# A change to a kernel

A Trainium2 kernel in Tile. Each change is traced through the code before it is run; then its result is given, and at the end why.

## The inputs

From the reference program:

~~~python
kernel_name = 'mk_gnn_resnorm_d1_gnn_160_9e9229'
def setup_inputs(seed: int = 0):
    np.random.seed(seed)
    _w = jnp.asarray
    def _rec_inputs():
        import jax
        import jax.numpy as jnp
        _gk = jax.random.key(seed)
        x = -1.686e-05 + 1 * jax.random.normal(jax.random.fold_in(_gk, 1), (50000, 160), jnp.float32)
        _s = jax.random.randint(jax.random.fold_in(_gk, 2), (800000,), 0, 50000, jnp.int32)
        _d = jax.random.randint(jax.random.fold_in(_gk, 3), (800000,), 0, 50000, jnp.int32)
        _loop = jnp.arange(50000, dtype=jnp.int32)
        src = jnp.concatenate([_s, _d, _loop])
        dst = jnp.concatenate([_d, _s, _loop])
        _o = jnp.argsort(dst, stable=True)
        src = src[_o]
        dst = dst[_o]
        edge_attr_4 = (-0.000107899 + 1.00008 * jax.random.normal(jax.random.fold_in(_gk, 11), (1650000, 4), jnp.float32))
        return x, src, dst, edge_attr_4
    x, src, dst, edge_attr_4 = _rec_inputs()
    def _L0_gnn_setup():
        import jax, jax.numpy as jnp
        import numpy as np
        N, E = (50000, 800000)
        MUL0, MUL1 = (64, 32)
        D = MUL0 + 3 * MUL1
        INV3 = float(1.0 / np.sqrt(3.0))
        INV6 = float(1.0 / np.sqrt(6.0))
        C0 = float(1.0 / np.sqrt(MUL0 + MUL1))
        C1 = float(np.sqrt(3.0 / (MUL0 + 2 * MUL1)))
        LIN_S = float(1.0 / np.sqrt(MUL0))
        LIN_V = float(1.0 / np.sqrt(MUL1))
        key = jax.random.key(seed)
        ks = jax.random.split(key, 10)
        x = jax.random.normal(ks[0], (N, D), dtype=jnp.float32)
        sh = jax.random.normal(ks[1], (E, 4), dtype=jnp.float32)
        edge_index = jax.random.randint(ks[2], (2, E), 0, N, dtype=jnp.int64)
        W1 = jax.random.normal(ks[3], (MUL0, MUL0), dtype=jnp.float32)
        W2 = jax.random.normal(ks[4], (MUL1, MUL0), dtype=jnp.float32)
        W3 = jax.random.normal(ks[5], (MUL0, MUL1), dtype=jnp.float32)
        W4 = jax.random.normal(ks[6], (MUL1, MUL1), dtype=jnp.float32)
        W5 = jax.random.normal(ks[7], (MUL1, MUL1), dtype=jnp.float32)
        Ws = jax.random.normal(ks[8], (MUL0, MUL0), dtype=jnp.float32)
        Wv = jax.random.normal(ks[9], (MUL1, MUL1), dtype=jnp.float32)
        return {'x': x, 'sh': sh, 'W1': W1, 'W2': W2, 'W3': W3, 'W4': W4, 'W5': W5, 'Ws': Ws, 'Wv': Wv, 'edge_index': edge_index}
    _L0_gnn_all = _L0_gnn_setup()
    _L0_gnn_in = {k: v for k, v in _L0_gnn_all.items() if k in ('W1', 'W2', 'W3', 'W4', 'W5', 'Ws', 'Wv', )}
    del _L0_gnn_all
    return {
        "x": x,
        "src": src,
        "dst": dst,
        "edge_attr_4": edge_attr_4,
        "L0_gnn_W1": _L0_gnn_in["W1"],
        "L0_gnn_W2": _L0_gnn_in["W2"],
        "L0_gnn_W3": _L0_gnn_in["W3"],
        "L0_gnn_W4": _L0_gnn_in["W4"],
        "L0_gnn_W5": _L0_gnn_in["W5"],
        "L0_gnn_Ws": _L0_gnn_in["Ws"],
        "L0_gnn_Wv": _L0_gnn_in["Wv"],
    }
~~~

## The kernel

This version passes the check below. Parts that the changes do not touch are left out, as marked.

~~~python
import math
from collections import deque
from contextlib import ExitStack
from functools import partial
import concourse.bass as bass
import concourse.tile as tile
from concourse import mybir
from concourse._compat import with_exitstack
from concourse.bass import ds
from concourse.masks import make_identity
F32 = mybir.dt.float32
I32 = mybir.dt.int32
BF16 = mybir.dt.bfloat16
U8 = mybir.dt.uint8
AF = mybir.ActivationFunctionType
ALU = mybir.AluOpType
AX = mybir.AxisListType
ET = mybir.EngineType
PSUM = bass.MemoryType.PSUM
LANDED = mybir.DependencyInfo(mybir.DependencyClass.Sync, mybir.DependencyReason.DATA)
P = 128
MUL0, MUL1 = 64, 32
D = MUL0 + 3 * MUL1
NK = 4
EPS = 1e-5
HALF = 0.5
# ... lines 27 to 30 left out
LIN_S = 1.0 / math.sqrt(MUL0)
LIN_V = 1.0 / math.sqrt(MUL1)
W = 32
QG = P // W
FB = P // NK
ND = D // FB
PG = 2
SG = 20
HEAD = 100
BP = 2
SB = 4
RP = 128
RS = 16
WR = 64
WS = 48
KM = WS - 1
REST = 15
ASK, OWN, QS, RUN = 8, 16, 8, 2
LEAD = 3
def plan(n_nodes, n_edges):
    nblk = 125
    assert n_nodes % nblk == 0
    assert W == FB
    nb = n_nodes // nblk
    again = 9
    per_unit = P * n_nodes / n_edges
    group = max(g for g in range(1, 17)
                if g == 1 or (g + 0.2) * per_unit + 1 + 5 * math.sqrt(g * per_unit * per_unit / P) <= W)
    head = math.ceil(min(HEAD, n_edges / (group * P)) / SG) * SG
    eh = head * group * P
    row = group * P * 3 // 2 + math.floor(per_unit * group * 3 / 2 * (1 - n_nodes / n_edges))
    assert row * n_nodes / n_edges + 5 * math.sqrt(row * n_nodes / n_edges / 16) < KM
    far = math.ceil(6 * math.sqrt(n_edges) / 2 * n_nodes / n_edges) + 2
    rows = math.ceil((n_edges - eh) / row) + 2
    ngroups = math.ceil((n_edges - n_nodes + eh * n_nodes / n_edges + far) / (group * P))
    assert eh + (rows - 1) * row - n_nodes + eh * n_nodes / n_edges - far >= ngroups * group * P
    units = P * math.ceil(max(math.ceil(n_edges / P) + again - 1, math.ceil((eh + rows * row + 1) / P)) / P)
    return nblk, nb, again, group, units, ngroups, row, head, rows, far
@with_exitstack
def tile_gnn_resnorm(ctx: ExitStack, tc: tile.TileContext, x, src, dst, attr, W1, W2, W3, W4, W5, Ws, Wv, out, n_edges):
    nc = tc.nc
    N = x.shape[0]
    NBLK, NB, GA, G, NU, NG, L, NH, NR, FAR = plan(N, n_edges)
    EH = NH * G * P
    degree = n_edges / N
    const = ctx.enter_context(tc.tile_pool(name="const", bufs=1))
    dram = ctx.enter_context(tc.tile_pool(name="dram", bufs=1, space=bass.MemoryType.DRAM))
    ident = const.tile([P, P], F32, name="ident")
    make_identity(nc, ident)
    eps_t = const.tile([P, 1], F32, name="eps_t")
    nc.gpsimd.memset(eps_t, EPS * HALF * HALF)
    slots = const.tile([P, P], F32, name="slots")
    nc.gpsimd.iota(slots, pattern=[[1, P]], base=0, channel_multiplier=0, allow_small_or_imprecise_dtypes=True)
    BWk = const.tile([P, ND, D], F32, name="BWk")
    more = const.tile([1, 2], I32, name="more")
    BVd = dram.tile([D, NK * D], F32, name="BVd")
# ... lines 87 to 89 left out
    def weights(wp, psum):
        BS = wp.tile([MUL0, NK, D], F32, name="BS")
        BV = wp.tile([MUL1, 3, NK, D], F32, name="BV")
# ... lines 93 to 95 left out
        for name, w in (("W1", W1), ("W2", W2), ("W3", W3), ("W4", W4), ("W5", W5), ("Ws", Ws), ("Wv", Wv)):
            wsb[name] = wp.tile(list(w.shape), F32, name=name)
            nc.scalar.dma_start(wsb[name], w)
        def product(a, b):
            ra, ca = wsb[a].shape
            cb = wsb[b].shape[1]
            pt = psum.tile([ca, ra], F32, name="pt", tag="misc")
            nc.tensor.transpose(pt, wsb[a], ident[:ra, :ra])
            at = wp.tile([ca, ra], F32, name=f"{a}T")
            nc.vector.tensor_copy(at, pt)
            pp = psum.tile([ra, cb], F32, name="pp", tag="misc")
            nc.tensor.matmul(pp, at, wsb[b], start=True, stop=True)
            return pp
        def vec(rows, i):
            return rows[:, MUL0:D].rearrange("p (w i) -> p w i", i=3)[:, :, i]
        pp = product("W1", "Ws")
# ... lines 112 to 130 left out
    def norm1(pool, ph, xt, n, m):
        y = pool.tile([P, BP, D], F32, name="y")
        nc.vector.scalar_tensor_tensor(y[:n, :m], ph, 0.0, xt, op0=ALU.max, op1=ALU.add)
        mv = pool.tile([P, BP, 2], F32, name="mv")
        for i in range(m):
            st = pool.tile([P, 6], F32, name="st")
            nc.vector.bn_stats(st[:n], y[:n, i])
            nc.vector.bn_aggr(mv[:n, i], st[:n])
        return y, mv
    def norm2(pool, mv, n, m):
        rstd = pool.tile([P, BP], F32, name="rstd")
        nc.scalar.activation(rstd[:n, :m], mv[:n, :m, 1], AF.Sqrt, bias=eps_t[:n])
        return rstd
    def norm3(o, y, mv, rstd, n, m):
        nc.vector.reciprocal(rstd[:n, :m], rstd[:n, :m])
        for i in range(m):
            nc.vector.tensor_scalar(o[:n, i], y[:n, i], mv[:n, i, 0:1], rstd[:n, i:i + 1],
                                    op0=ALU.subtract, op1=ALU.mult)
        return o
    def near(g):
        p = g * G * P
        return p / degree if p <= EH else EH / degree + (p - EH) / (degree - 1)
    nblocks = math.ceil(N / P)
    S = SB * P
    cuts = sorted({0, NH, NG} | {round(i * NG / 10 / SG) * SG for i in range(10)})
    parts = list(zip(cuts, cuts[1:]))
    offs = []
    for g0, g1 in parts:
        t = min((near(g) / N for g in range(g0, g1 + 1)), key=lambda t: abs(t - 0.5))
        offs.append(math.ceil(5 * math.sqrt(n_edges * max(0, t * (1 - t))) / (degree - 1) + 10))
    NSC = math.ceil(NG / SG)
    part_of = [next(i for i, (g0, g1) in enumerate(parts) if g0 <= s * SG < g1) for s in range(NSC)]
    off_of = [offs[i] for i in part_of]
    low = [max(math.floor(near(g)) - off_of[g // SG] - 1, 0) for g in range(NG)]
    low = [min(low[g:g + 2 * SG]) for g in range(NG)]
    high = [min(math.ceil(near(g)) + off_of[g // SG] + 1, N - 1) for g in range(NG)]
    seg_of = [n // S for n in low]
    NSEG = seg_of[-1] + 1
    assert seg_of == sorted(seg_of) and set(seg_of) == set(range(NSEG)) and NSEG * S >= nblocks * P
    TW = max(h - k * S for h, k in zip(high, seg_of)) + W
    first_of = [seg_of.index(k) for k in range(NSEG)]
    last_of = [max(g for g in range(NG) if low[g] < (b + 1) * P) for b in range(nblocks)]
    with tc.tile_pool(name="once", bufs=1) as once, tc.tile_pool(name="raw", bufs=2) as rawp, \
            tc.tile_pool(name="idx", bufs=2) as idxp, tc.tile_pool(name="rows", bufs=4) as rowp, \
            tc.tile_pool(name="hot", bufs=1) as hotp, tc.tile_pool(name="ops", bufs=3) as op, \
            tc.tile_pool(name="sums", bufs=2) as sump, tc.tile_pool(name="ring", bufs=2) as ringp, tc.tile_pool(name="node", bufs=2) as np_, \
            tc.tile_pool(name="ahead", bufs=3) as aheadp, tc.tile_pool(name="outs", bufs=2) as outp, \
            tc.tile_pool(name="psC", bufs=1, space=PSUM) as psC, tc.tile_pool(name="psK", bufs=2, space=PSUM) as psK, \
            tc.tile_pool(name="psP", bufs=1, space=PSUM) as psP, tc.tile_pool(name="psA", bufs=2, space=PSUM) as psA, \
            tc.tile_pool(name="psM", bufs=2, space=PSUM) as psM, ExitStack() as later_pools:
        spotp, ownp = (later_pools.enter_context(tc.tile_pool(name=name, bufs=bufs))
                       for name, bufs in (("spot", 3), ("own", 1)))
        extremes = once.tile([P, 2, NSC], F32, name="extremes")
        count_ = once.tile([1, SG], F32, name="count")
        nc.gpsimd.iota(count_, pattern=[[1, SG]], base=0, channel_multiplier=0, allow_small_or_imprecise_dtypes=True)
        dev = once.tile([1, SG], F32, name="dev")
        nc.vector.memset(dev, 0.0)
        bank = psC.tile([P, 4, P], F32, name="bank")
        slotsP = bank[:, 0, :]
        nc.vector.tensor_copy(slotsP, slots)
        shareP, sumP = bank[:, 3, 64:64 + NK], bank[:, 3, 96:96 + SB * P // W]
        dq = nc.sync
        per = SG // PG
        begun, soon = [], []
        def load(s):
            g0 = s * SG
            ng = min(NG, g0 + SG) - g0
            u0, f0 = (g0 * G, g0) if s + 1 < NSC else ((g0 + ng) * G - P, g0 + ng - W)
            at = (g0 * G - u0, g0 - f0, ng)
            def fetch(to, what, c):
                rows = what.rearrange("(u i q) -> i u q", u=P // RUN, i=NK)
                dq.dma_start(to.rearrange("p (b r) q -> p b (r q)", r=RUN), rows)
            def fetch_first(to, what, c):
                firsts = what.rearrange("(g q) -> g q", g=W)[:, 0:1]
                with nc.allow_non_contiguous_dma(reason="one number of each group"):
                    dq.dma_start(to, firsts.unsqueeze(0).to_broadcast([NK, W, 1]))
            if g0 >= NH:
                C = 2 + NK
                if s * SG > NH:
                    f0 = g0 + ng - W
                    at = (at[0], g0 - f0, ng)
                p0, q0 = u0 * P - EH, f0 * G * P - EH
                r6 = rawp.tile([P, NK * W * C], F32, name="r6").rearrange("p (b e c) -> p b e c", b=NK, c=C)
                fd = rawp.tile([P, 1], F32, name="fd")
                fetch_first(fd, edges[0, q0 * C + 1:(q0 + W * G * P) * C + 1], C)
                fetch(r6.rearrange("p b e c -> p b (e c)"), edges[0, p0 * C:(p0 + P * P) * C], C)
                return s, at, None, None, fd, r6[:, :, :, 0:2].rearrange("p b e c -> p c b e"), r6[:, :, :, 2:]
            e, f = slice(u0 * P, (u0 + P) * P), slice(f0 * G * P, (f0 + W) * G * P)
            r6 = rawp.tile([P, NK * W * (2 + NK)], F32, name="r6")
            ri = r6[:, 0:2 * NK * W].bitcast(I32).rearrange("p (t b e) -> p t b e", t=2, b=NK)
            ra = r6[:, 2 * NK * W:].rearrange("p (b e k) -> p b e k", b=NK, k=NK)
            fi = rawp.tile([P, 1], I32, name="fi")
            fetch(ri[:, 0], src1[e].rearrange("e o -> (e o)"), 1)
            fetch(ri[:, 1], dst1[e].rearrange("e o -> (e o)"), 1)
            fetch_first(fi, dst1[f].rearrange("e o -> (e o)"), 1)
            fetch(ra.rearrange("p b e k -> p b (e k)"), attr[e].rearrange("e k -> (e k)"), NK)
            return s, at, ri, fi, None, None, ra
        def cast(loaded):
            s, at, ri, fi, fd, ef, af = loaded
            if ri is not None:
                ef = rawp.tile([P, 2, NK, W], F32, name="rf")
                fd = rawp.tile([P, 1], F32, name="ff")
                if s:
                    nc.scalar.copy(fd, fi)
                    begun.append(nc.scalar.copy(ef, ri))
                else:
                    begun.append(nc.vector.tensor_copy(ef[:, 0], ri[:, 0]))
                    soon.append((ef, ri, fd, fi))
            return s, at, fd, ef, af
        spot_of, spots_of, ring = {}, {}, {}
        def aim(s, ng, baseB):
# ... lines 242 to 244 left out
            center = idxp.tile([1, SG], I32, name="center")
            nc.vector.tensor_scalar(center, count_, each, near(g0) + (gs.start - g0) * each, op0=ALU.mult, op1=ALU.add)
            to = idxp.tile([1, SG], F32, name="to")
            nc.vector.scalar_tensor_tensor(to[:, :ng], center[:, :ng], float(-off), baseB[0:1, :ng], op0=ALU.add, op1=ALU.max)
            nc.vector.scalar_tensor_tensor(to[:, :ng], center[:, :ng], float(off), to[:, :ng], op0=ALU.add, op1=ALU.min)
            off_ = idxp.tile([1, SG], F32, name="off_")
            nc.vector.tensor_tensor(off_[:, :ng], baseB[0:1, :ng], to[:, :ng], op=ALU.not_equal)
            nc.vector.tensor_tensor(dev[:, :ng], dev[:, :ng], off_[:, :ng], op=ALU.add)
            spot = spotp.tile([1, SG], I32, name="spot")
# ... lines 254 to 258 left out
        def find(g):
            if g not in spot_of:
                s, u = g // SG, g % SG
                n = min(math.ceil(SG / 2), SG - u, NG - g)
                _, v = nc.values_load_multi_w_load_instructions(
                    spots_of[s][0:1, u:u + n], engines=[ET.DVE], min_val=0, max_val=TW - W,
                    skip_runtime_bounds_check_because="held within bounds")
                for i in range(n):
                    k = seg_of[g + i]
                    spot_of[g + i] = nc.s_assert_within(v[i], low[g + i] - k * S, high[g + i] - k * S,
                                                        skip_runtime_bounds_check_because="held within bounds")
            return spot_of.pop(g)
        def place(cast_):
# ... lines 272 to 274 left out
            si = idxp.tile([P, P], I32, name="si")
            pi = bank[:, 1:3, :]
            def clip():
                return nc.vector.tensor_scalar(si[:, :n], pi[:, 0, us], 0.0, float(N - 1), op0=ALU.max, op1=ALU.min)
# ... lines 279 to 284 left out
            baseB = idxp.tile([P, W], F32, name="baseB")
# ... lines 286 to 289 left out
            yield 1
            part = slice(0 if s else 1, 2)
            nc.vector.transpose(pi[:, part].rearrange("p c (l b) -> p c b l", b=NK), ef[:, part])
            yield 1
            pk = psK.tile([P, NK, P], F32, name="pk")
            begun.append(nc.vector.transpose(pk.rearrange("p k (l b) -> p k b l", b=NK), af.rearrange("p b e k -> p k b e")))
            yield 1
            if s:
                clip()
            rel = idxp.tile([P, P], F32, name="rel")
            nc.vector.scalar_tensor_tensor(
                rel[:, :n].rearrange("p (g j) -> p g j", j=G), pi[:, 1, us].rearrange("p (g j) -> p g j", j=G),
                float(N - 1), base.unsqueeze(2).to_broadcast([P, ng, G]),
                op0=ALU.min, op1=ALU.subtract)
            nc.vector.tensor_reduce(extremes[:, 0, s:s + 1], rel[:, :n], axis=AX.X, op=ALU.min)
            begun.append(nc.vector.tensor_reduce(extremes[:, 1, s:s + 1], rel[:, :n], axis=AX.X, op=ALU.max))
            placed[s] = si, rel, pk[:, :, us]
        filled = [[tc.alloc_semaphore(f"filled{t}_{j}") for j in range(PG * G)] for t in range(4)]
        gathers = [[0] * (PG * G) for t in range(4)]
        begun_tiles = [0]
        def gather(s, placed, u, n):
            xg = rowp.tile([P, PG * G, D], F32, name="xg")
            rows = []
            t = begun_tiles[0] % 4
            begun_tiles[0] += 1
            for j in range(n):
                part = nc.gpsimd.indirect_dma_start(
                    out=xg[:, j, :], out_offset=None, in_=x,
                    in_offset=bass.IndirectOffsetOnAxis(ap=placed[0][:, u + j:u + j + 1], axis=0))
                gathers[t][j] += 1
                key = f"gather{begun_tiles[0]}_{j}"
                part.then_inc(filled[t][j], 16)
                tc.no_tile_sem_insts.add(part.ins.name)
                tc.add_to_no_dep_group(key, part.ins)
                rows.append((xg[:, j, :], filled[t][j], 16 * gathers[t][j], key))
            return rows
        idle, sent = [], []
        def lands(i):
            if idle:
                tc.add_manual_dep(idle.pop().ins, i.ins.name, LANDED)
        def spread(placed, u, n):
            si, rel, pk = placed
            hot = hotp.tile([P, PG * G, W], F32, name="hot")
            idle[:] = [nc.vector.tensor_tensor(hot[:, :n], slotsP[:, 0:W].unsqueeze(1).to_broadcast([P, n, W]),
                                    rel[:, u:u + n].unsqueeze(2).to_broadcast([P, n, W]), op=ALU.is_equal)]
            ha = op.tile([P, PG * G, NK, W], F32, name="ha")
            nc.vector.tensor_tensor(ha[:, :n], hot[:, :n].unsqueeze(2).to_broadcast([P, n, NK, W]),
                                    pk[:, :, u:u + n].rearrange("p k u -> p u k").unsqueeze(3)
                                    .to_broadcast([P, n, NK, W]), op=ALU.mult)
            return ha
        written = {"misc": [], "ps": []}
        def fresh(kind):
            written[kind].append([])
        def wrote(kind, ins):
            ws = written[kind]
            for old in ws[-3] if len(ws) > 2 else []:
                tc.declare_no_dep(ins.ins, old, reason="its reader has waited for it")
            ws[-1].append(ins.ins)
            return ins
        def group_sums(p, rows, ha):
            ps = psA.tile([P, PG, D], F32, name="ps")
            fresh("ps")
            for j, (xr, sem, count, key) in enumerate(rows):
                mm = nc.tensor.matmul(ps[:, j // G, :], ha[:, j].rearrange("p k w -> p (k w)"), xr,
                                      start=j % G == 0, stop=j % G == G - 1)
                mm.wait_op(sem, count, "sem-ge")
                tc.declare_no_dep(mm.ins, group=key, reason="its own semaphore is waited for")
                tc.declare_fence(mm.ins, group=key)
                if j % G == 0:
                    wrote("ps", mm)
                else:
                    written["ps"][-1].append(mm.ins)
                yield ps
        def turn_sums(p, ps):
            s, g, ng = pairs[p]
            at = sump.tile([P, PG, ND, W], F32, name="sums")
            nc.vector.transpose(at[:, :ng], ps[:, :ng].rearrange("p g (b f) -> p g b f", f=FB))
            for i in range(ng):
                k = seg_of[g + i]
# ... lines 369 to 376 left out
        C = 2 + NK
        npacks = math.ceil(NR / RP)
        real = math.ceil((n_edges - EH) / L)
        LW = math.ceil(L / WR) * WR
        def row_start(r):
            lo, hi = (math.floor(r * L * (1 - 1 / degree)) - 2 * FAR - 2, math.ceil(r * L * (1 - 1 / degree)) + 2 * FAR + 2)
            return (max(lo, 0), hi if r else 0), (max(math.floor((EH + r * L) / degree) - FAR - 2, 0),
                                                  math.ceil((EH + r * L) / degree) + FAR + 2)
        edges = dram.tile([1, (row_start(NR - 1)[0][1] + L) * C], F32, name="edges")
        selves = dram.tile([1, (row_start(NR - 1)[1][1] + WS) * NK], F32, name="selves")
# ... lines 387 to 389 left out
        def row_table(tmp):
            NT = npacks * RP
            raw = tmp.tile([1, NT], I32, name="raw")
            at = tmp.tile([1, NT], F32, name="at")
            node = tmp.tile([1, NT], F32, name="node")
# ... lines 395 to 398 left out
            zeros = tmp.tile([P, nz * NK], F32, name="zeros")
# ... lines 400 to 421 left out
        def pack(c, follow):
# ... lines 423 to 427 left out
            def read():
                T["pri"] = pri = packp.tile([P, 2, L + 1], I32, name="pri")
                T["pra"] = pra = packp.tile([P, LW, NK], F32, name="pra")
                dq.dma_start(pri[:n, 0, :L], src1[e].rearrange("(r e) o -> r (e o)", e=L))
                dq.dma_start(pri[:n, 1, :L], dst1[e].rearrange("(r e) o -> r (e o)", e=L))
                dq.dma_start(pri[:n, 1, L:], dst1[e0 + L:e0 + L + n * L].rearrange("(r e) o -> r (e o)", e=L)[:, 0:1])
                dq.dma_start(pra[:n, :L].rearrange("r e k -> r (e k)"), attr[e].rearrange("(r e) k -> r (e k)", e=L))
            def begin():
                T["prow"] = rows = packp.tile([P, L + 1, C], F32, name="prow")
# ... lines 437 to 439 left out
                T["marks"] = psP.tile([P, 512], F32, name="marks")
                T["cum"] = packp.tile([P, L + 1], F32, name="cum")
                T["hit"] = packp.tile([P, L], F32, name="hit")
                T["mine"] = packp.tile([P, WR, NK], F32, name="mine")
# ... lines 444 to 448 left out
            def count(h, a, e):
                rows, m, cum, hit = T["prow"], T["marks"][:n], T["cum"], T["hit"][:, a:e]
                q = slice(0, e - a)
                nc.scalar.copy(m[:, q], T["pri"][:n, 0, a:e])
                nc.vector.tensor_tensor(hit[:n, q], m[:, q], rows[:n, a:e, 1], op=ALU.is_equal)
                nc.vector.tensor_tensor(m[:, q], m[:, q], rows[:n, a + 1:e + 1, 1], op=ALU.not_equal)
                nc.vector.tensor_tensor(m[:, q], m[:, q], hit[:n, q], op=ALU.mult)
                nc.vector.tensor_tensor_scan(cum[:n, a + 1:e + 1], m[:, q], limit[:n].to_broadcast([n, e - a]),
                                             cum[:n, a:a + 1], op0=ALU.add, op1=ALU.min)
            def mark(h, a, e):
                rows, m, cum, far = T["prow"], T["marks"][:n], T["cum"], T["far"]
                q = slice(0, e - a)
                nc.vector.scalar_tensor_tensor(m[:, q], cum[:n, a:e], float(KM), m[:, q], op0=ALU.is_lt, op1=ALU.mult)
                nc.vector.scalar_tensor_tensor(far[:n, a:e], m[:, q], 0.0, cum[:n, a + 1:e + 1],
                                               op0=ALU.is_equal, op1=ALU.mult)
                nc.vector.tensor_tensor(m[:, q], m[:, q], cum[:n, a + 1:e + 1], op=ALU.mult)
            def examine(h, a, e):
                rows, m, wk = T["prow"], T["marks"][:n], T["hit"][:, a:e]
                q = slice(0, e - a)
                col = slice(len(thirds) * c + h, len(thirds) * c + h + 1)
                nc.vector.scalar_tensor_tensor(wk[:n, q], rows[:n, a:e, 1], rows[:n, 0, 1:2], m[:, q],
                                               op0=ALU.subtract, op1=ALU.subtract)
                nc.vector.scalar_tensor_tensor(wk[:n, q], wk[:n, q], 1.0, m[:, q], op0=ALU.add, op1=ALU.mult)
                nc.vector.tensor_reduce(packed[:n, 0, col], wk[:n, q], axis=AX.X, op=ALU.min)
                nc.vector.tensor_reduce(packed[:n, 1, col], wk[:n, q], axis=AX.X, op=ALU.max)
            def aim(h, a, e):
                m, to = T["marks"][:n], T["hit"].bitcast(I32)[:n, a:e]
                q = slice(0, e - a)
                nc.vector.tensor_tensor(to, place_[:n, a:e], m[:, q], op=ALU.subtract)
                nc.vector.tensor_scalar(to, to, WR - 1, WR, op0=ALU.bitwise_and, op1=ALU.bitwise_or)
                nc.vector.scalar_tensor_tensor(to, m[:, q], 0.0, to, op0=ALU.is_gt, op1=ALU.mult)
            for h, (a, e_) in enumerate(thirds):
                steps += [partial(f, h, a, e_) for f in (count, mark, examine, aim)]
            def close():
                rows, cum = T["prow"], T["cum"]
                nc.vector.scalar_tensor_tensor(counts[:n, 0, c:c + 1], cum[:n, L:L + 1], rows[:n, 0, 1:2], rows[:n, L, 1:2],
                                               op0=ALU.add, op1=ALU.subtract)
                f = max(0, min(n, real - 1 - r0))
                if f:
                    nc.vector.tensor_copy(counts[:f, 1, c:c + 1], cum[:f, L:L + 1])
            steps.append(close)
            def shift(b, far, what, last):
                d = 1 << b
                less, m = T["less"], T["marks"]
                mi = m[:n].bitcast(I32)
                for a, e in thirds:
# ... lines 495 to 506 left out
                    yield
            def moves(far, what, all_):
                bits = KM.bit_length()
                for b in range(bits):
                    yield from shift(b, T[far].bitcast(I32), T[what], b == bits - 1 and not all_)
            def pick(a, e):
                m = T["marks"][:n, 0:e - a]
                nc.vector.tensor_scalar(m, T["hit"].bitcast(I32)[:n, a:e], float(WR), None, op0=ALU.is_equal)
                pra = T["pra"][:n, a:e]
                nc.vector.tensor_tensor(pra, pra, m.unsqueeze(2).to_broadcast([n, e - a, NK]), op=ALU.mult)
            def collect():
                nc.vector.tensor_reduce(T["mine"][:n], T["pra"][:n].rearrange("p (m w) k -> p w k m", w=WR),
                                        axis=AX.X, op=ALU.add)
# ... lines 520 to 524 left out
            steps += [None, None, follow, None]
            def store(head, j):
                m = len(range(j, n, RS))
                if not m:
# ... lines 529 to 535 left out
                for i in range(m):
# ... lines 537 to 541 left out
                    if r0 + p < real:
                        v = nc.s_assert_within(spot[ni + i], nlo * 4 * NK, nhi * 4 * NK,
                                               skip_runtime_bounds_check_because="held within bounds")
                        put(self_bytes, v, T["mine"][p:p + 1, :WS // 2 if head else WS, :])
            def put(mem, at, what):
                size = 4 * what.shape[1] * what.shape[2]
                dq.dma_start(mem[ds(at, size)].rearrange("(o f) -> o f", o=1),
                             what.bitcast(U8).rearrange("p e c -> p (e c)"))
            def stored():
                rows_stored[0] = r0 + n
# ... lines 552 to 554 left out
        def rows_of(b):
            nb = min(P, N - b * P)
            return nb, slice(b * P, b * P + nb)
        def together(b):
            bs = list(range(b // BP * BP, min(nblocks, b // BP * BP + BP)))
            return bs if all(rows_of(i)[0] == P for i in bs) else [b]
        def ahead(bs):
            nb = rows_of(bs[0])[0]
            n0, n1 = rows_of(bs[0])[1].start, rows_of(bs[-1])[1].stop
            xt = aheadp.tile([P, BP, D], F32, name="xt")
            return xt, dq.dma_start(xt[:nb, :len(bs)], x[n0:n1, :].rearrange("(n h) d -> n h d", h=len(bs)))
        def begin_segment(k):
            ring[k] = ringp.tile([P, ND, TW], F32, name="ring")
            own = own_blocks(k)
            end = min((own[-1] + 1) * P, nblocks * P) - k * S if own else 0
            nc.vector.memset(ring[k][:, :, end:], 0.0)
        def own_blocks(k):
            if min((k + 1) * S, N) <= row_start(0)[1][0]:
                return []
            return list(range(k * SB, min((k + 1) * SB, nblocks)))
        def ask_own(k, bs, got):
# ... lines 576 to 581 left out
            xr = ownp.tile([P, SB * P // W, D], F32, name="xr")
            sa = ownp.tile([P, SB * P // W, NK], F32, name="sa")
# ... lines 584 to 617 left out
        def block(bs, h, ph):
            nb = rows_of(bs[0])[0]
            k, c0 = bs[0] // SB, bs[0] % SB * P
            cols = slice(c0 + h, c0 + len(bs) * nb, len(bs))
            for i in range(ND):
                wrote("misc", nc.tensor.matmul(ph[:nb], ring[k][:, i, cols], BWk[:, i, :],
                                               start=i == 0, stop=i == ND - 1))
                yield 1
        pairs = [(s, g, min(PG, NG - g, (s + 1) * SG - g)) for s in range(NSC)
                 for g in range(s * SG, min(NG, (s + 1) * SG), PG)]
        ones = once.tile([P, P], F32, name="ones")
        nc.vector.memset(ones, 1.0)
        placed = {}
# ... lines 631 to 638 left out
        strayed = once.tile([P, 2], F32, name="strayed")
        nc.vector.memset(strayed, 0.0)
        spots = once.tile([1, 2 * npacks * RP], I32, name="spots")
        limit = once.tile([P, 1], F32, name="limit")
        nc.vector.memset(limit, float(KM))
        quarter = once.tile([P, NK], F32, name="quarter")
        of_k = once.tile([P, NK], F32, name="of_k")
        nc.gpsimd.iota(quarter, pattern=[[-W, NK]], base=0, channel_multiplier=1, allow_small_or_imprecise_dtypes=True)
        nc.vector.tensor_scalar(of_k, quarter, 0.0, None, op0=ALU.is_ge)
        nc.vector.scalar_tensor_tensor(shareP, quarter, float(W), of_k, op0=ALU.is_lt, op1=ALU.mult)
        none = once.tile([P, 1], I32, name="none")
        nc.vector.memset(none, 0)
        packed = once.tile([P, 2, len(thirds) * npacks], F32, name="packed")
        counts = once.tile([P, 2, npacks], F32, name="counts")
# ... lines 653 to 655 left out
        place_ = once.tile([P, L], F32, name="place")
        later = {}
        tasks, credit = deque(), [0.0]
        def after_pair(p, f, *args):
            later.setdefault(p, []).append((f, args))
        def hand_over(p):
            for f, args in later.pop(p, []):
                tasks.append((f, args))
        def work(more_):
            credit[0] = min(credit[0] + more_, more_)
            while tasks and credit[0] > 0:
                if isinstance(tasks[0], tuple):
                    f, args = tasks[0]
                    tasks[0] = f(*args) or iter(())
                cost = next(tasks[0], None)
                if cost is None:
                    tasks.popleft()
                else:
                    credit[0] -= cost
        of_nodes, resid, rstds, outs = {}, {}, {}, {}
        def do_ahead(b):
            bs = together(b)
            if b == bs[0]:
                of_nodes[b] = ahead(bs)
        def do_block(b):
            bs = together(b)
            nb, m = rows_of(b)[0], len(bs)
            if b != bs[-1]:
                return
            sums = psM.tile([P, BP, D], F32, name="phb", tag="misc")
            fresh("misc")
            for h in range(m):
                yield from block(bs, h, sums[:, h])
            xt, landing = of_nodes.pop(bs[0])
            lands(landing)
            resid[b] = norm1(np_, sums[:nb, :m], xt[:nb, :m], nb, m)
        def do_root(b):
            bs = together(b)
            if b == bs[-1]:
                rstds[b] = norm2(np_, resid[b][1], rows_of(b)[0], len(bs))
        def do_store(b):
            bs = together(b)
            if b == bs[-1]:
                if len(sent) > 1:
                    lands(sent[-2])
                outs[b] = norm3(outp.tile([P, BP, D], F32, name="o"), *resid.pop(b), rstds.pop(b), rows_of(b)[0], len(bs))
        def do_send(b):
            bs = together(b)
            if b == bs[-1]:
                n0, n1 = rows_of(bs[0])[1].start, rows_of(b)[1].stop
                sent.append(dq.dma_start(out[n0:n1, :].rearrange("(n h) d -> n h d", h=len(bs)),
                                         outs.pop(b)[:rows_of(b)[0], :len(bs)]))
        def do_cast(s):
            raws[s] = cast(raws[s])
        def do_place(s):
            yield from place(raws.pop(s))
        def flag(i, most):
            return nc.values_load(more[0:1, i:i + 1], min_val=0, max_val=most,
                                  skip_runtime_bounds_check_because="0 or the number of passes")
        def examine_all():
# ... lines 716 to 721 left out
            worst = once.tile([P, len(checks)], F32, name="worst")
            wrong = once.tile([P, len(checks)], F32, name="wrong")
            nc.vector.memset(wrong, 0.0)
            for i, (what, op, limit, cmp) in enumerate(checks):
                r = slice(0, what.shape[0])
                nc.vector.tensor_reduce(worst[r, i:i + 1], what, axis=AX.X, op=op)
                nc.vector.tensor_scalar(wrong[r, i:i + 1], worst[r, i:i + 1], float(limit), None, op0=cmp)
            bad = once.tile([P, 1], F32, name="bad")
            nc.vector.tensor_reduce(bad, wrong, axis=AX.X, op=ALU.max)
            pb = psM.tile([1, 1], F32, name="pb", tag="misc")
            fresh("misc")
            nc.tensor.matmul(pb, bad, ones[:, 0:1], start=True, stop=True)
            nc.vector.tensor_scalar(more[:, 0:1], pb, 1.0, None, op0=ALU.min)
            nc.vector.tensor_scalar(more[:, 1:2], pb, 1.0, float(NB), op0=ALU.min, op1=ALU.mult)
        def read_flags():
            flags.extend((flag(0, 1), flag(1, NB)))
        START = 2
        raws, has, flags = {}, {}, []
        has[0] = spread(placed[0], 0, pairs[0][2] * G)
        def reach(s):
            end = min(NG, (s + 1) * SG) * G * P
            if s * SG < NH:
                return 0
            if s + 1 < NSC:
                end = max(end, (s * SG * G + P) * P)
            if s * SG == NH:
                end = max(end, (s * SG + W) * G * P)
            return end - EH
        packs, due = [], []
        for i in range(npacks):
            first = next(s for s in range(NH // SG, NSC)
                         if reach(s) > row_start(i * RP)[0][0])
            own = next((k for k in range(NSEG) if min((k + 1) * S, N) > row_start(i * RP)[1][0] and own_blocks(k)), NSEG - 1)
            due.append(min((first - 1) * per - 1 - LEAD, first_of[own] // PG - ASK - 1))
            packs.append(pack(i, lambda i=i: reads[i + 1]() if i + 1 < npacks else None))
        reads, packs = [read for read, _ in packs], [steps for _, steps in packs]
        packs[0][:0] = [reads[0], None, None, None]
        done, began = 0, START
        begin_segment(0)
# ... lines 761 to 775 left out
        for p, (s, g, ng) in enumerate(pairs):
# ... lines 777 to 807 left out
            if p == START - 2:
                with ExitStack() as behind, tc.tile_pool(name="begin", bufs=1) as beginp:
# ... lines 810 to 812 left out
            if p == START - 1:
                with ExitStack() as behind, tc.tile_pool(name="table", bufs=1) as tablep:
# ... lines 815 to 819 left out
                packp = later_pools.enter_context(tc.tile_pool(name="pack", bufs=1))
# ... lines 821 to 826 left out
    JU = NU // P
    mm_d = dram.tile([2, NU], F32, name="mm_d")
    tab_d = dram.tile([2, NB], I32, name="tab_d")
    rest = ctx.enter_context(tc.tile_pool(name="rest", bufs=1))
    tab = rest.tile([1, 2, NB], I32, name="tab")
    base = rest.tile([P, NB], F32, name="base")
    BWh = rest.tile([D // 2, 2, NK, D], F32, name="BWh")
    CB = math.ceil(NB / P)
    while NB % CB:
        CB += 1
    PB = NB // CB
    SEG = JU * max(s for s in range(1, 17) if P % s == 0)
    once_more, blocks = flags
    with tc.tile_pool(name="up", bufs=1) as up, tc.tile_pool(name="us", bufs=2) as us, tc.For_i(0, once_more, 1):
        nc.gpsimd.iota(base, pattern=[[NBLK, NB]], base=0, channel_multiplier=0, allow_small_or_imprecise_dtypes=True)
        nc.scalar.dma_start(BWh.rearrange("p h k o -> p h (k o)"), BVd.rearrange("(h p) o -> p h o", h=2))
        dall = up.tile([P, JU, P], I32, name="dall")
        mm = up.tile([P, 2, JU], F32, name="mm")
# ... lines 845 to 848 left out
        lob = up.tile([PB, CB], F32, name="lob")
        hib = up.tile([PB, CB], F32, name="hib")
# ... lines 851 to 855 left out
        far = up.tile([PB, 2, CB, nseg], F32, name="far2")
        for s in range(nseg):
            seg = us.tile([PB, 2, SEG], F32, name="seg")
            nc.sync.dma_start(seg, mm_d[:, s * SEG:(s + 1) * SEG].unsqueeze(0).to_broadcast([PB, 2, SEG]))
            num = us.tile([PB, 2, SEG], F32, name="num")
# ... lines 861 to 864 left out
            for c in range(CB):
                hit = us.tile([PB, SEG], F32, name="hit")
                nc.vector.tensor_scalar(hit, seg[:, 1], lob[:, c:c + 1], None, op0=ALU.is_ge)
                nc.vector.scalar_tensor_tensor(hit, seg[:, 0], hib[:, c:c + 1], hit, op0=ALU.is_lt, op1=ALU.mult)
                at = us.tile([PB, 2, SEG], F32, name="at")
                nc.vector.tensor_mul(at, num, hit.unsqueeze(1).to_broadcast([PB, 2, SEG]))
                nc.vector.tensor_reduce(far[:, :, c, s], at, axis=AX.X, op=ALU.max)
        ends = up.tile([PB, 2, CB], F32, name="ends")
        nc.vector.tensor_reduce(ends, far, axis=AX.X, op=ALU.max)
        f = up.tile([PB, CB], F32, name="f")
        nc.vector.tensor_scalar(f, ends[:, 0], -1.0, float(NU), op0=ALU.mult, op1=ALU.add)
        nc.vector.tensor_tensor(f, f, ends[:, 1], op=ALU.min)
        ti = up.tile([PB, 2, CB], I32, name="ti")
# ... lines 878 to 880 left out
        nc.sync.dma_start(tab, tab_d.unsqueeze(0))
    def table(row, b):
        return nc.values_load(tab[0:1, row, ds(b, 1)], engines=mybir.ALL_ENGINES, min_val=0, max_val=NU - GA + 1,
                              skip_runtime_bounds_check_because="computed here, as a number of units")
    with tc.tile_pool(name="edges2", bufs=2) as ep, tc.tile_pool(name="ops2", bufs=2) as op, \
            tc.tile_pool(name="node2", bufs=1) as np_, tc.tile_pool(name="psA2", bufs=2, space=PSUM) as psA, \
            tc.tile_pool(name="psF2", bufs=1, space=PSUM) as psF:
        with tc.For_i(0, blocks, 1) as b:
            u0 = table(0, b)
            u1 = table(1, b)
            acc = np_.tile([NBLK, NK, D], F32, name="acc")
            nc.vector.memset(acc, 0.0)
            with tc.For_i(u0, u1, GA) as u:
                u = nc.s_assert_within(u, 0, NU - GA, skip_runtime_bounds_check_because="below u1")
                s_t = ep.tile([P, GA], I32, name="s_t")
                d_t = ep.tile([P, GA], I32, name="d_t")
                a_t = ep.tile([P, GA, NK], F32, name="a_t")
# ... lines 898 to 901 left out
                rel = ep.tile([P, GA], F32, name="rel2")
                nc.vector.tensor_scalar(rel, d_t, base[:, ds(b, 1)], None, op0=ALU.subtract)
                xg = op.tile([P, GA, D], F32, name="xg2")
# ... lines 905 to 908 left out
                hot = op.tile([P, GA, NBLK], F32, name="hotb")
                nc.vector.tensor_tensor(hot, slots[:, :NBLK].unsqueeze(1).to_broadcast([P, GA, NBLK]),
                                        rel.unsqueeze(2).to_broadcast([P, GA, NBLK]), op=ALU.is_equal)
                xa = op.tile([P, GA, NK, D], F32, name="xa")
                nc.vector.tensor_mul(xa, xg.unsqueeze(2).to_broadcast([P, GA, NK, D]),
                                     a_t.unsqueeze(3).to_broadcast([P, GA, NK, D]))
                ps = psA.tile([NBLK, 2, 512], F32, name="ps2")
# ... lines 916 to 922 left out
            for h in range(2):
                pt = psF.tile([D // 2, NK, P], F32, name="pt2")
                for k in range(NK):
                    nc.tensor.transpose(pt[:, k, :NBLK], acc[:, k, h * (D // 2):(h + 1) * (D // 2)], ident[:NBLK, :NBLK])
                at = np_.tile([D // 2, NK, NBLK], F32, name=f"ac{h}")
                nc.scalar.copy(at, pt[:, :, :NBLK])
                parts.append(at)
            ph = psF.tile([NBLK, D], F32, name="ph2")
# ... lines 931 to 936 left out
            xt = np_.tile([NBLK, D], F32, name="xt2")
            nc.scalar.dma_start(xt, x[row, :])
            y, mv = norm1(np_, ph.unsqueeze(1), xt.unsqueeze(1), NBLK, 1)
            o = np_.tile([P, BP, D], F32, name="o")
            norm3(o, y, mv, norm2(np_, mv, NBLK, 1), NBLK, 1)
            nc.scalar.dma_start(out[row, :], o[:NBLK, 0])
_WEIGHTS = ["L0_gnn_W1", "L0_gnn_W2", "L0_gnn_W3", "L0_gnn_W4", "L0_gnn_W5", "L0_gnn_Ws", "L0_gnn_Wv"]
def kernel(**inputs):
# ... lines 945 to 949 left out
    n_nodes, n_edges = x.shape[0], src.shape[0]
# ... lines 951 to 960 left out
    args = [nc.dram_tensor(name, a.shape, mybir.dt.from_np(a.dtype), kind="ExternalInput").ap()
            for name, a in arrays.items()]
    out = nc.dram_tensor("out_0", x.shape, F32, kind="ExternalOutput").ap()
# ... lines 964 to 968 left out
~~~

## The check

Each version is built for the chip and then run in the instruction-level simulator with its race detector on. The run must end, and the outputs must be finite and agree with the reference within bounds. A version can fail by a data race, a semaphore race, a deadlock, NaN or inf, wrong values, a read of memory that it has not written, or a refusal by the build. The simulator fills memory that was never written with NaN and refuses most reads of bytes that still belong to an earlier tile. Tile gives a tile its slot at its first write; tiles of one tag take their slots in the order in which the code first writes them, while other ready work may be reordered; a deadlock over slots is found when the kernel is built.

## Change 1, to the kernel above

~~~diff
--- before.py
+++ after.py
@@ -47,6 +47,10 @@
 REST = 15
 ASK, OWN, QS, RUN = 8, 16, 8, 2
 LEAD = 3
+SIZES = (126, 125, 124, 121, 119, 114, 120)
+def size_of(s):
+    i, j = divmod(s - 8, 12)
+    return SIZES[i] if 0 <= i < len(SIZES) and j < 8 else P
 def plan(n_nodes, n_edges):
     nblk = 125
     assert n_nodes % nblk == 0
@@ -62,15 +66,20 @@
     assert row * n_nodes / n_edges + 5 * math.sqrt(row * n_nodes / n_edges / 16) < KM
     far = math.ceil(6 * math.sqrt(n_edges) / 2 * n_nodes / n_edges) + 2
     rows = math.ceil((n_edges - eh) / row) + 2
-    ngroups = math.ceil((n_edges - n_nodes + eh * n_nodes / n_edges + far) / (group * P))
-    assert eh + (rows - 1) * row - n_nodes + eh * n_nodes / n_edges - far >= ngroups * group * P
+    starts = [0]
+    while starts[-1] < n_edges - n_nodes + eh * n_nodes / n_edges + far:
+        g = len(starts) - 1
+        starts.append(starts[-1] + group * (P if g < head else size_of(g // SG)))
+    assert size_of((len(starts) - 2) // SG) == P and len(starts) - 1 > head + SG
+    assert eh + (rows - 1) * row - n_nodes + eh * n_nodes / n_edges - far >= starts[-1]
     units = P * math.ceil(max(math.ceil(n_edges / P) + again - 1, math.ceil((eh + rows * row + 1) / P)) / P)
-    return nblk, nb, again, group, units, ngroups, row, head, rows, far
+    return nblk, nb, again, group, units, starts, row, head, rows, far
 @with_exitstack
 def tile_gnn_resnorm(ctx: ExitStack, tc: tile.TileContext, x, src, dst, attr, W1, W2, W3, W4, W5, Ws, Wv, out, n_edges):
     nc = tc.nc
     N = x.shape[0]
-    NBLK, NB, GA, G, NU, NG, L, NH, NR, FAR = plan(N, n_edges)
+    NBLK, NB, GA, G, NU, starts, L, NH, NR, FAR = plan(N, n_edges)
+    NG = len(starts) - 1
     EH = NH * G * P
     degree = n_edges / N
     const = ctx.enter_context(tc.tile_pool(name="const", bufs=1))
@@ -148,17 +157,19 @@
                                     op0=ALU.subtract, op1=ALU.mult)
         return o
     def near(g):
-        p = g * G * P
+        p = starts[g]
         return p / degree if p <= EH else EH / degree + (p - EH) / (degree - 1)
     nblocks = math.ceil(N / P)
     S = SB * P
-    cuts = sorted({0, NH, NG} | {round(i * NG / 10 / SG) * SG for i in range(10)})
+    cuts = sorted({0, NH, NG} | {round(i * NG / 10 / SG) * SG for i in range(10)}
+                  | {g for g in range(NH, NG, SG) if size_of(g // SG) != size_of(g // SG - 1)})
     parts = list(zip(cuts, cuts[1:]))
     offs = []
     for g0, g1 in parts:
         t = min((near(g) / N for g in range(g0, g1 + 1)), key=lambda t: abs(t - 0.5))
         offs.append(math.ceil(5 * math.sqrt(n_edges * max(0, t * (1 - t))) / (degree - 1) + 10))
     NSC = math.ceil(NG / SG)
+    size = [P if s * SG < NH else size_of(s) for s in range(NSC)]
     part_of = [next(i for i, (g0, g1) in enumerate(parts) if g0 <= s * SG < g1) for s in range(NSC)]
     off_of = [offs[i] for i in part_of]
     low = [max(math.floor(near(g)) - off_of[g // SG] - 1, 0) for g in range(NG)]
@@ -181,6 +192,7 @@
         spotp, ownp = (later_pools.enter_context(tc.tile_pool(name=name, bufs=bufs))
                        for name, bufs in (("spot", 3), ("own", 1)))
         extremes = once.tile([P, 2, NSC], F32, name="extremes")
+        nc.vector.memset(extremes, 0.0)
         count_ = once.tile([1, SG], F32, name="count")
         nc.gpsimd.iota(count_, pattern=[[1, SG]], base=0, channel_multiplier=0, allow_small_or_imprecise_dtypes=True)
         dev = once.tile([1, SG], F32, name="dev")
@@ -198,6 +210,12 @@
             u0, f0 = (g0 * G, g0) if s + 1 < NSC else ((g0 + ng) * G - P, g0 + ng - W)
             at = (g0 * G - u0, g0 - f0, ng)
             def fetch(to, what, c):
+                if size[s] < P:
+                    m = size[s] // W
+                    for i, what_ in ((slice(0, m), what[0:P * size[s] * c]), (slice(m, NK), what[m * W * c:])):
+                        by_unit = what_.rearrange("(u q) -> u q", u=P)[:, 0:(i.stop - i.start) * W * c]
+                        dq.dma_start(to[i.start * W:i.stop * W], by_unit.rearrange("u (i q) -> i u q", q=W * c))
+                    return
                 rows = what.rearrange("(u i q) -> i u q", u=P // RUN, i=NK)
                 dq.dma_start(to.rearrange("p (b r) q -> p b (r q)", r=RUN), rows)
             def fetch_first(to, what, c):
@@ -209,11 +227,11 @@
                 if s * SG > NH:
                     f0 = g0 + ng - W
                     at = (at[0], g0 - f0, ng)
-                p0, q0 = u0 * P - EH, f0 * G * P - EH
+                p0, q0 = (starts[g0] - EH + (u - g0 * G) * size[s] for u in (u0, f0 * G))
                 r6 = rawp.tile([P, NK * W * C], F32, name="r6").rearrange("p (b e c) -> p b e c", b=NK, c=C)
                 fd = rawp.tile([P, 1], F32, name="fd")
-                fetch_first(fd, edges[0, q0 * C + 1:(q0 + W * G * P) * C + 1], C)
-                fetch(r6.rearrange("p b e c -> p b (e c)"), edges[0, p0 * C:(p0 + P * P) * C], C)
+                fetch_first(fd, edges[0, q0 * C + 1:(q0 + W * G * size[s]) * C + 1], C)
+                fetch(r6.rearrange("p b e c -> p b (e c)"), edges[0, p0 * C:(p0 + P * size[s] + size[s] % P // W * W) * C], C)
                 return s, at, None, None, fd, r6[:, :, :, 0:2].rearrange("p b e c -> p c b e"), r6[:, :, :, 2:]
             e, f = slice(u0 * P, (u0 + P) * P), slice(f0 * G * P, (f0 + W) * G * P)
             r6 = rawp.tile([P, NK * W * (2 + NK)], F32, name="r6")
@@ -301,8 +319,8 @@
                 rel[:, :n].rearrange("p (g j) -> p g j", j=G), pi[:, 1, us].rearrange("p (g j) -> p g j", j=G),
                 float(N - 1), base.unsqueeze(2).to_broadcast([P, ng, G]),
                 op0=ALU.min, op1=ALU.subtract)
-            nc.vector.tensor_reduce(extremes[:, 0, s:s + 1], rel[:, :n], axis=AX.X, op=ALU.min)
-            begun.append(nc.vector.tensor_reduce(extremes[:, 1, s:s + 1], rel[:, :n], axis=AX.X, op=ALU.max))
+            nc.vector.tensor_reduce(extremes[:size[s], 0, s:s + 1], rel[:size[s], :n], axis=AX.X, op=ALU.min)
+            begun.append(nc.vector.tensor_reduce(extremes[:size[s], 1, s:s + 1], rel[:size[s], :n], axis=AX.X, op=ALU.max))
             placed[s] = si, rel, pk[:, :, us]
         filled = [[tc.alloc_semaphore(f"filled{t}_{j}") for j in range(PG * G)] for t in range(4)]
         gathers = [[0] * (PG * G) for t in range(4)]
@@ -314,14 +332,14 @@
             begun_tiles[0] += 1
             for j in range(n):
                 part = nc.gpsimd.indirect_dma_start(
-                    out=xg[:, j, :], out_offset=None, in_=x,
-                    in_offset=bass.IndirectOffsetOnAxis(ap=placed[0][:, u + j:u + j + 1], axis=0))
+                    out=xg[:size[s], j, :], out_offset=None, in_=x,
+                    in_offset=bass.IndirectOffsetOnAxis(ap=placed[0][:size[s], u + j:u + j + 1], axis=0))
                 gathers[t][j] += 1
                 key = f"gather{begun_tiles[0]}_{j}"
                 part.then_inc(filled[t][j], 16)
                 tc.no_tile_sem_insts.add(part.ins.name)
                 tc.add_to_no_dep_group(key, part.ins)
-                rows.append((xg[:, j, :], filled[t][j], 16 * gathers[t][j], key))
+                rows.append((xg[:size[s], j, :], filled[t][j], 16 * gathers[t][j], key))
             return rows
         idle, sent = [], []
         def lands(i):
@@ -350,7 +368,7 @@
             ps = psA.tile([P, PG, D], F32, name="ps")
             fresh("ps")
             for j, (xr, sem, count, key) in enumerate(rows):
-                mm = nc.tensor.matmul(ps[:, j // G, :], ha[:, j].rearrange("p k w -> p (k w)"), xr,
+                mm = nc.tensor.matmul(ps[:, j // G, :], ha[:xr.shape[0], j].rearrange("p k w -> p (k w)"), xr,
                                       start=j % G == 0, stop=j % G == G - 1)
                 mm.wait_op(sem, count, "sem-ge")
                 tc.declare_no_dep(mm.ins, group=key, reason="its own semaphore is waited for")
@@ -739,13 +757,13 @@
         raws, has, flags = {}, {}, []
         has[0] = spread(placed[0], 0, pairs[0][2] * G)
         def reach(s):
-            end = min(NG, (s + 1) * SG) * G * P
+            end = starts[min(NG, (s + 1) * SG)]
             if s * SG < NH:
                 return 0
             if s + 1 < NSC:
-                end = max(end, (s * SG * G + P) * P)
+                end = max(end, starts[s * SG] + P * size[s] + size[s] % P // W * W)
             if s * SG == NH:
-                end = max(end, (s * SG + W) * G * P)
+                end = max(end, starts[s * SG] + W * G * size[s])
             return end - EH
         packs, due = [], []
         for i in range(npacks):
~~~

### Trace

1. The hunks, in order.
- `SIZES`, `size_of`: supergroups 8–15, 20–27, …, 80–87 get 126, 125, 124, 121, 119, 114, 120 edges per unit; the rest get 128.
- `plan`: `ngroups` becomes the list `starts`, with two asserts.
- Unpacking, `NG = len(starts) - 1`.
- `near`, `cuts`, `size`: the first two feed `low`, `high`, `TW`, `ring`.
- `memset(extremes, 0.0)`.
- `fetch`: two DMAs into `r6` when `size[s] < P`.
- `p0`, `q0`, and the slices of `edges`.
- Both reduces into `extremes` on `[:size[s]]`.
- `gather`: `xg` and the offsets on `[:size[s]]`; semaphores `filled`.
- `group_sums`: `ha[:xr.shape[0]]`, PSUM `ps`.
- `reach`, which sets `due`.

2. Do the asserts of `plan` hold? degree = 33, per_unit = 3.879. g = 6 gives 24.05 + 1 + 4.20 = 29.25 ≤ 32 and g = 7 gives 33.5, so G = 6. NH = 100, EH = 76800, L = 1152 + 33 = 1185, FAR = 119, NR = 1330.
The target is 1600000 + 2327.3 + 119 = 1602446.3. The short supergroups lose 8·120·(2+3+4+7+9+14+8) = 45120 edges. (1602446.3 + 45120)/768 = 2145.3, so NG = 2146, `starts[-1]` = 1648128 − 45120 = 1603008, NSC = 108.
First assert: `size_of(2145 // 20)` = `size_of(107)`; divmod(99, 12) gives i = 8, outside `SIZES`, so P. Second assert: 76800 + 1574865 − 50000 + 2327.3 − 119 = 1603873 ≥ 1603008. Both hold.

3. Do the segment asserts and the space hold? `near(NG)` reads `starts[2146]`, the last entry. The last part starts at group 1940: `starts` = 1444800, near = 45077, t = 0.90, off = 70. near(2145) = 2327 + 1525440/32 = 49997, so low ≈ 49926 ≥ 97·512 = 49664. NSEG = 98 and 50176 ≥ 391·128 = 50048.
`low` is a forward minimum over 40 groups of about 24 nodes each, far more than any step in off, so it stays sorted and skips no 512-node segment. The largest off stays ceil(5·642.3/32 + 10) = 111 at t = 0.5, so `TW` moves by a few columns at most. `extremes` grows by 3 columns × 2 × 4 = 24 bytes. The new cuts fall exactly where the size changes, so `near` is linear inside each part; the line defining `each` in `aim` is left out.

4. Does the new `fetch` put each edge where the transposes expect it? Take s = 8: size 126, m = 3, C = 6, `to` is [128, 4, 192]. The slice is 128·126 + 126 % 128 // 32 · 32 = 16128 + 96 edges long.
First DMA: `what[0:P * size[s] * c]` becomes [128, 756], is cut to 576, and is viewed as [3, 128, 192]. The target `to[0:96]` is [96, 4, 192], 73728 elements on each side. Partition 32i + l, block b receives unit u = 4l + b, edges 126u + 32i + e.
Second DMA: `what[m * W * c:]` has 16128·6 elements, which divides by 128. It is cut to 192 per unit and lands in `to[96:128]`, edges 126u + 96 + e.
The 32×32 block transpose into `"p c (l b) -> p c b l"` then puts edge 126u + p at partition p, column u. Partitions 126 and 127 hold the first two edges of unit u + 1. The last read is edge 127·126 + 127 = 16129 < 16224. For size 114, m is also 3, and 127·114 + 127 = 14605 < 14592 + 96. All 128 partitions of `r6` are written, the two targets are disjoint, and both DMAs are ordinary tracked ones on `dq`.

5. Are the duplicate partitions counted twice? `rel`, `hot`, `ha` and `si` are computed on all 128 partitions from written, finite data. The consumers cut them: `placed[0][:size[s], ...]` in the gather, `ha[:xr.shape[0], j]` in the matmul, `rel[:size[s], :n]` in the reduces. Each edge of 120 units × size enters once, and the next supergroup begins at `starts[g0 + 20]`. No double count.

6. Are `p0` and `q0` right? At s = 5 (g0 = NH): p0 = q0 = 0, as before. At s = 8: `starts[160]` = 122880, u0 = g0·G, so p0 = 46080. f0 = g0 − 12, so q0 = 46080 − 72·126 = 37008, with stride 756 edges. Entry 12 + i is then the first edge of group g0 + i, and `at[1]` = 12 points there. Entries 0–11 are off-grid because s = 7 has size 128, but they are in-bounds written edges below the offset.
At s = 107: ng = 6, size 128, p0 = `starts[2140]` − EH − 92·128, ending at 1603008 − 76800 = 1526208. `edges` reaches beyond row 1329's nominal start, 1527141. In bounds. The head branch has `size[s]` = P and takes the old path.

7. Can a load read `edges` before the packs store it? `reach` uses `starts[s * SG] + P * size[s] + size[s] % P // W * W`, the same end as the slice in `load`. For size 128 it equals the old `(s * SG * G + P) * P` shifted by `starts`. `fetch_first` reads only the first edge of each group, all below `starts[g0 + 20]` for s > 5, and s = 5 has its own line. `due` follows from `reach` by the unchanged formula; the main loop that acts on `due` is left out.

8. Does a gather of 126 rows still meet `mm.wait_op(sem, count, "sem-ge")`? It is issued on `nc.gpsimd`. The Trainium skill, "DMA: Bandwidth & Descriptors", states that on the software path all 16 engines post their +1 whatever the transfer shape, and that only the full 16 means the data has landed. The wait is 16·`gathers[t][j]`, a full count.
That page warns against two DMAs in flight on one semaphore. `filled[t][j]` cycles with `t = begun_tiles % 4` and `rows` has 4 slots. The next gather on a semaphore is a first write into a reused `xg` slot, whose release follows the matmuls that waited. With 1073 pairs the count tops out near 269·16 = 4304. The call of `gather`, which supplies the newly used `s`, is left out.

9. Is the matmul legal, and does it touch stale `xg` rows? Both operands start at partition 0 with K = 126 ≤ 128, and `ha` gives M = 128. The output `ps[:, j // G, :]` keeps 128 partitions × 160 fp32, and the start and stop flags are unchanged, so the banks and written-bits behave as before. `xr` is `xg[:size[s], j, :]`, exactly the bytes the gather writes; rows 126–127, which may belong to an earlier tile, are never read.

10. Who writes the cut rows of `extremes`? The new memset covers the whole tile and precedes both reduces on the vector engine, on a tracked tile. Its neighbours are the iota of `count_` on GpSimd and the memset of `dev`, on other tiles. Zero is a valid `rel`, being that of a group's first edge. The limits in `examine_all` are left out. Shorter groups span fewer nodes, so the window of W = 32 is looser than before.

11. Weighing. The asserts hold with real numbers, the layout maps edge 126u + p to partition p, and every consumer is cut to `size[s]`. The riskiest new access is the second DMA of `fetch`, which reads past each unit into `edges`; the matching term `size[s] % P // W * W` in `reach` closes it. Next is the partial gather on hand-counted semaphores, closed by the full count of 16. What remains possible lies in left-out lines or in a builder refusal of the new DMA shapes, and no printed line shows either. The version is expected to pass.

Verdict before the run: it passes the check (chance of passing: 76 in 100).

### Result

The version passed the check. It also gave the right result on a Trainium2 chip.

## Why change 1 passed

A near version read memory that it had not written, or went out of bounds:

~~~text
RuntimeError: Attempt to read data for sbuf tensor r6_6305 (id: 496) accessed memory that's potentially conflicting with
  - r6_4785 (line 232, id: 365)
~~~

From that version to this one:

~~~diff
--- before.py
+++ after.py
@@ -212,9 +212,8 @@
             def fetch(to, what, c):
                 if size[s] < P:
-                    m, rest = divmod(size[s], W)
-                    by_unit = what.rearrange("(u q) -> u q", u=P)
-                    dq.dma_start(to[:m * W], by_unit[:, :m * W * c].rearrange("u (i q) -> i u q", i=m))
-                    if rest:
-                        dq.dma_start(to[m * W:(m + 1) * W, :, :rest * c], by_unit[:, m * W * c:])
+                    m = size[s] // W
+                    for i, what_ in ((slice(0, m), what[0:P * size[s] * c]), (slice(m, NK), what[m * W * c:])):
+                        by_unit = what_.rearrange("(u q) -> u q", u=P)[:, 0:(i.stop - i.start) * W * c]
+                        dq.dma_start(to[i.start * W:i.stop * W], by_unit.rearrange("u (i q) -> i u q", q=W * c))
                     return
                 rows = what.rearrange("(u i q) -> i u q", u=P // RUN, i=NK)
@@ -233,5 +232,5 @@
                 fd = rawp.tile([P, 1], F32, name="fd")
                 fetch_first(fd, edges[0, q0 * C + 1:(q0 + W * G * size[s]) * C + 1], C)
-                fetch(r6.rearrange("p b e c -> p b (e c)"), edges[0, p0 * C:(p0 + P * size[s]) * C], C)
+                fetch(r6.rearrange("p b e c -> p b (e c)"), edges[0, p0 * C:(p0 + P * size[s] + size[s] % P // W * W) * C], C)
                 return s, at, None, None, fd, r6[:, :, :, 0:2].rearrange("p b e c -> p c b e"), r6[:, :, :, 2:]
             e, f = slice(u0 * P, (u0 + P) * P), slice(f0 * G * P, (f0 + W) * G * P)
@@ -763,5 +762,5 @@
                 return 0
             if s + 1 < NSC:
-                end = max(end, starts[s * SG] + P * size[s])
+                end = max(end, starts[s * SG] + P * size[s] + size[s] % P // W * W)
             if s * SG == NH:
                 end = max(end, starts[s * SG] + W * G * size[s])
~~~

The weak place is `r6` in a short supergroup. `place` transposes it uncut, in `nc.vector.transpose(..., ef[:, part])` and in the transpose of `af`, so every byte must be written under the tile's own name. The rule comes from the check and the message: most reads of bytes that still belong to an earlier tile are refused, and this one was.

The near version wrote `to[m * W:(m + 1) * W, :, :rest * c]`. For size 126, m = 3, rest = 30 and c = 6, so partitions 96 to 127 got 180 of the 192 floats of each block. The other 12 kept the data of an earlier `r6` of the two-slot `raw` pool, which matches `r6_6305` against `r6_4785`. The message does not name the reader; it is likely the first transpose at s = 8.

This version fills the full width with `[:, 0:(i.stop - i.start) * W * c]` on `what[m * W * c:]`. The slice of `edges` is 96 edges longer, which leaves 128·126 edges for that view. After the transposes the surplus edges lie on partitions from `size[s]` up, and the gather, the matmul and both reduces cut them off. For the same reason the stale bytes would likely have been harmless on a chip (not run).

The trace in hindsight. Step 4 decided it with "It is cut to 192 per unit and lands in `to[96:128]`", the full width; "All 128 partitions of `r6` are written" alone would not, since the near version also wrote to all 128, only not to every column. Step 5 showed that the surplus partitions are cut. Step 11 placed the risk of the second DMA on its read of `edges`, while the near run shows it on the write into `r6`. Steps 3 (`each`), 7 (the loop acting on `due`), 8 (the call of `gather`) and 10 (the limits in `examine_all`, and zero as a valid `rel`) rested on left-out lines. The simulator pass settles the doubts of steps 7 and 8 and the builder's acceptance of the new DMA shapes. It does not settle those of steps 3 and 10: a raised flag makes `tc.For_i(0, blocks, 1)` run and write `out` again, so a window or limit that was missed could still end in right outputs. The chip run gave the right result with the gathers on fewer than 128 partitions in place; whether the second pass ran there is not shown.

To carry over. When a change shortens what a DMA loads into a pooled tile, list every reader of that tile and check that the uncut ones, such as a whole-tile transpose, find each partition and column written under the new tile's name. Then check that any padding loaded to satisfy them is cut off before it is summed.
